# A change to a kernel

A Trainium2 kernel in raw Bass. Each change is traced through the code before it is run; then its result is given, and at the end why.

## The inputs

The reference program's inputs, by name, type and shape:

~~~text
x: float32 [50000, 128]
src: int32 [25000]
dst: int32 [25000]
edge_attr_16: float32 [25000, 16]
L0_gnn_W1: float32 [128, 256]
L0_gnn_b1: float32 [256]
L0_gnn_W2: float32 [256, 128]
L0_gnn_b2: float32 [128]
L1_gnn_w1l: float32 [128, 128]
L1_gnn_b1l: float32 [128]
L1_gnn_w1r: float32 [128, 128]
L1_gnn_w2l: float32 [128, 128]
L1_gnn_b2l: float32 [128]
L1_gnn_w2r: float32 [128, 128]
L2_gnn_lin_w: float32 [3, 128, 128]
L2_gnn_edge_w1: float32 [3, 16, 128]
L2_gnn_edge_b1: float32 [3, 128]
L2_gnn_edge_w2: float32 [3, 128, 128]
L2_gnn_edge_b2: float32 [3, 128]
L2_gnn_bias: float32 [3, 128]
L2_gnn_ln_w: float32 [3, 128]
L2_gnn_ln_b: float32 [3, 128]
L3_gnn_W_in: float32 [128, 128]
L3_gnn_a_src_in: float32 [2, 64]
L3_gnn_a_dst_in: float32 [2, 64]
L3_gnn_b_in: float32 [128]
L3_gnn_W_h: float32 [2, 128, 128]
L3_gnn_a_src_h: float32 [2, 2, 64]
L3_gnn_a_dst_h: float32 [2, 2, 64]
L3_gnn_b_h: float32 [2, 128]
L3_gnn_W_out: float32 [128, 128]
L3_gnn_a_src_out: float32 [2, 64]
L3_gnn_a_dst_out: float32 [2, 64]
L3_gnn_b_out: float32 [128]
~~~

## The kernel

This version passes the check below. Parts that the changes do not touch are left out, as marked.

~~~python
import concourse.bass as bass
from concourse import mybir
from contextlib import ExitStack
P = 128
N = 50000
E = 25000
D = 128
ED = 16
T = -(-E // P)
EP = T * P
QUADS = T // 4
QR = 4 * P
HALF = T // 2
NROW = EP + N
GW = D + 2
# ... lines 16 to 21 left out
KINDS = ["X", "C1", "C2", "S1", "S2", "LA", "LA", "LB", "GA", "GA", "GA", "GZ"]
class Steps:
    def __init__(self, sem, order, by=1, start=0, stages=KINDS, turns=QUADS):
        self.sem, self.order, self.by, self.start, self.stages, self.turns = sem, order, by, start, stages, turns
    def at(self, stage, turn, step=None):
        names = self.order.get(self.stages[stage], ())
        before = self.turns * sum(len(self.order.get(k, ())) for k in self.stages[:stage])
        k = 0 if step is None else names.index(step) + 1
        return turn * (self.by * len(names)) + (self.start + self.by * (before + k))
    def last(self, stage, turn, step):
        return self.at(stage, turn, step) - self.by * len(self.order[self.stages[stage]])
def gnn_program(nc, a, out):
# ... lines 34 to 37 left out
    with ctx:
# ... lines 39 to 46 left out
        TAB.update({s: dram(f"table{s}", (NROW, GW)) for s in (8, 9, 10, 11)})
# ... lines 48 to 59 left out
        b1l = sb("b1l", [P, 1])
        linw = sb("linw", [P, 3, D])
# ... lines 62 to 67 left out
        WX = sb("WX", [P, 4, GW + 2])
# ... lines 69 to 92 left out
        G = sb("G", [P, T, GW])
# ... lines 94 to 96 left out
        M = sb("M", [P, 4, GW])
        idx_slot = sb("idx_slot", [P, 8], i32)
        node_slot = sb("node_slot", [P, 4, 2])
        S = sb("S", [P, 8, P])
        LO = sb("LO", [1, 8, P])
        C = sb("C", [1, GW])
        OWN = sb("OWN", [P, 4, GW])
        XIN = sb("XIN", [P, 4, D])
        U = sb("U", [P, 4, D])
        GN = sb("GN", [P, 4, D])
        UT = sb("UT", [P, QR])
        OT = sb("OT", [P, QR])
        H1T = sb("H1T", [P, 2, QR])
        RO = sb("RO", [P, 4, GW])
# ... lines 111 to 131 left out
        PRO = [[lend(b * ROOM + 2560 + r * 520, 4, GW) for r in range(4)] for b in (0, 1)]
# ... lines 133 to 154 left out
        def bank(b, w=D, k=4):
            return PS[:, b, 0:k * w].rearrange("p (j c) -> p j c", j=k)
        def sums_of(h, j, w, rows=P):
            return PS[0:rows, 2 * h + j % 2, (j // 2) * GW:(j // 2) * GW + w]
        def all_sums(h, lo=0, hi=D):
            return PS[:, 2 * h:2 * h + 2, 0:2 * GW].rearrange("p b (k c) -> p k b c", k=2)[:, :, :, lo:hi]
        def by_bank(v):
            return v.rearrange("p (k b) c -> p k b c", b=2)
        def pair(b, w=GW):
            return PS[:, b:b + 2, :].rearrange("p b (j c) -> p (b j) c", j=2)[:, :, 0:w]
# ... lines 165 to 169 left out
        c_pool = sem("c_pool")
        p_set = sem("p_set")
        p_raw = sem("p_raw")
        p_fill = sem("p_fill")
        p_dve = sem("p_dve")
        p_v = sem("p_v")
        p_p = sem("p_p")
        p_va = sem("p_va")
        p_a = sem("p_a")
        p_ready = sem("p_ready")
        e_ld = sem("e_ld")
        e_split = Steps(sem("e_split"), {"E": ("high", "rest1", "mid", "rest2", "placed")}, 1, 0, ["E"], QUADS)
        e_tr = sem("e_tr")
        e_cp = sem("e_cp")
        e_st = sem("e_st")
        n_idx = sem("n_idx")
        n_val = sem("n_val")
        n_sc = [sem(f"n_sc{j}") for j in range(4)]
        n_g = [sem(f"n_g{j}") for j in range(4)]
        n_cp = sem("n_cp")
# ... lines 190 to 196 stand in the diff
        q_a = psteps("q_a", ("sd1", "g1", "gT1", "h1a", "t1", "sd2", "g2", "gT2", "h2", "rA", "sd3", "g3", "gT3",
                             "h8", "h9", "h10"))
        q_st = {t: psteps(f"q_st{t}_", (t,), 16) for t in ("t1", "t2", "t3", "t4", "t8", "t9", "t10", "t11", "out")}
        AGG = ("C1", "C2", "S1", "S2", "LA", "LB", "GA", "GZ")
        four = ("t3", "t2", "t1", "t0")
        def steps(name, order, by=1, start=0):
            return Steps(sem(name), order, by, start)
        idxed = steps("idxed", {k: ("slots",) for k in KINDS})
        gat = [steps(f"gat{j}", {k: ("rows",) for k in KINDS}, 16) for j in range(4)]
        m_free = steps("m_free", {k: four for k in ("C1", "C2", "S1", "S2", "GA", "GZ")}, 1, 4)
        sel = steps("sel", {k: four for k in AGG})
        agg = steps("agg", {k: four for k in AGG}, 1, 8)
        carry = steps("carry", {k: four for k in AGG})
        mprod = steps("mprod", {"LA": four, "LB": four, "GA": ("quad",), "GZ": ("quad",)}, 1, 4)
        own = steps("own", {k: ("rows",) for k in ("C1", "C2", "S1", "S2", "GA", "GZ")}, 16)
        xin = steps("xin", {k: ("rows",) for k in ("C2", "S2", "LB", "GZ")}, 16)
        eas = steps("eas", {k: ("attr",) for k in ("LA", "LB")}, 16)
        st_t = steps("st_t", {k: ("table",) for k in KINDS if k != "GZ"}, 16)
        st_x = steps("st_x", {k: ("rows",) for k in ("X", "C2", "S1", "S2", "LB")}, 16)
        st_o = [steps(f"st_o{j}", {"GZ": ("rows",)}, 16) for j in range(4)]
        vd = steps("vd", {
            "X": ("stats", "aggr", "rs", "nb"),
            "C1": ("own", "comb", "h1b"),
# ... lines 220 to 222 left out
            "LA": ("comb", "stats", "aggr", "rs", "nb"),
            "LB": ("comb", "stats", "aggr", "rs", "nb", "lnw", "lnb", "x", "stats2", "aggr2", "rs2", "nb2"),
            "GA": ("den", "comb", "dene", "rden", "norm"),
            "GZ": ("den", "comb", "dene", "rden", "norm", "bias", "x")})
        pd = steps("pd", {
            "C1": ("uT", "h1a", "h1b", "rows"), "S1": ("oT", "uT", "hT", "rA", "rB"), "S2": ("gT", "rows"),
            "LA": ("nT", "rows"), "LB": ("gT", "rows"), "GA": ("uT", "rows")}, 1, 4)
        ad = steps("ad", {
            "X": ("sd", "g"), "C1": ("uT", "h1a", "rows"), "C2": ("sd", "g"),
            "S1": ("oT", "uT", "hT", "rA"), "S2": ("sd", "g"),
            "LA": ("sd", "n", "nT", "rows"), "LB": ("sd", "n", "sd2", "g"),
            "GA": ("uT", "rows", "nv")})
        ad_t = steps("ad_t", {"S2": ("gT", "rows"), "LB": ("gT", "rows", "nv")})
        pd_e = steps("pd_e", {k: ("rT", "em") for k in ("LA", "LB")})
        ad_e = steps("ad_e", {k: ("rT",) for k in ("LA", "LB")})
# ... lines 238 to 247 left out
        LAST = QUADS - 1
# ... lines 249 to 252 left out
        def stage_stored(eng, s):
            for st in (st_t, st_x):
                if KINDS[s] in st.order:
                    eng.wait_ge(st.sem, st.at(s, LAST, st.order[KINDS[s]][-1]))
# ... lines 257 to 262 left out
        loads = [(w1[:, :], a["L0_gnn_W1"]), (w2[:, :, :], a["L0_gnn_W2"].rearrange("(b p) c -> p b c", p=P)),
# ... lines 264 to 266 left out
                 (b1l[:, :], a["L1_gnn_b1l"].rearrange("(p o) -> p o", o=1)),
                 (linw[:, :, :], a["L2_gnn_lin_w"].rearrange("l p c -> p l c")),
# ... lines 269 to 272 left out
                 (WX[:, 0, 0:D], a["L3_gnn_W_in"]), (WX[:, 1, 0:D], a["L3_gnn_W_h"][0]),
                 (WX[:, 2, 0:D], a["L3_gnn_W_h"][1]), (WX[:, 3, 0:D], a["L3_gnn_W_out"]),
# ... lines 275 to 293 left out
        def attention_middle(dve, v, link, s):
# ... lines 295 to 299 left out
            dve.wait_ge(m_free.sem, m_free.at(s, LAST, "t0"))
            v.tensor_copy(ES[:, :, :], G[:, :, D:GW].rearrange("p t h -> p h t")).then_inc(m_v.sem, 1)
# ... lines 302 to 385 left out
        def _(sp):
# ... lines 387 to 401 left out
            def load_x(m, b):
                if not isinstance(m, int) or m:
                    alone(sp, (q_v[b].sem, q_v[b].last(0, m, "xo")))
# ... lines 405 to 411 left out
            def keep_attention(m, b, then=None):
                for t, r in ((8, 2), (9, 3), (10, 0), (11, 1)):
                    keep(m, b, f"t{t}", (q_v[b].sem, q_v[b].at(0, m, f"r{t}")), PRO[b][r])
                    if t == 8 and then:
                        then()
                keep(m, b, "out", (q_v[b].sem, q_v[b].at(0, m, "xf")), PYT[b])
            def keep_norm(m, b, k):
                keep(m, b, f"t{2 * k - 1}", (q_a[b].sem, q_a[b].at(0, m, f"g{k}")), PGN[b])
            def keep_rows(m, b, k):
                keep(m, b, f"t{2 * k}", (q_a[b].sem, q_a[b].at(0, m, ("t1", "rA")[k - 1])), PRO[b][k - 1][:, :, 0:D])
# ... lines 422 to 462 left out
            for s, kind in STAGES[1:]:
# ... lines 464 to 469 left out
                def load(n):
                    first = isinstance(n, int) and n == 0
                    if kind in own.order:
                        used, step = {"S1": (pd, "oT")}.get(kind, (vd, "comb"))
                        sp.wait_ge(used.sem, used.at(s, n) if first else used.last(s, n, step))
                        w = GW if kind in hself.order else D
                        sp.dma_start(OWN[:, :, 0:w], quad_rows(OWN_SRC[s], quad(n))).then_inc(own.sem, 16)
                    if kind in xin.order:
                        sp.wait_ge(vd.sem, vd.at(s, n) if first else vd.last(s, n, "x"))
                        sp.dma_start(XIN[:, :, :], quad_rows(X_SRC[s], quad(n))).then_inc(xin.sem, 16)
                def store_x(n):
                    xstep = {"C2": "x", "S2": "x", "LB": "x"}.get(kind)
# ... lines 482 to 484 left out
                def store(n):
                    astep, rows = {"C2": ("g", GN[:, :, :]), "C1": ("rows", RO[:, :, 0:D]),
                                   "S1": ("rA", RO[:, :, 0:D]), "S2": ("rows", RO[:, :, 0:D]),
                                   "LA": ("rows", RO[:, :, 0:D]), "LB": ("rows", RO[:, :, :]),
                                   "GA": ("rows", RO[:, :, :])}[kind]
                    done = ad_t if kind in ad_t.order else ad
# ... lines 491 to 499 left out
                else:
                    behind = kind in ad_t.order
                    def turn(n):
                        at = n if isinstance(n, int) else 1
                        if kind in eas.order and at < LAST - 2:
# ... lines 505 to 507 left out
                        if behind and at:
                            store(n - 1)
                        store_x(n)
                        if not behind or at == LAST:
                            store(n)
                    if kind in eas.order:
# ... lines 514 to 522 left out
        def _(pool):
# ... lines 524 to 551 left out
            g.memset(GN[:, :, :], 0.0).then_inc(pd.sem, 4)
# ... lines 553 to 623 left out
            def gather_quad(s, table, idx, w, n, half):
# ... lines 625 to 629 left out
                for j in (3, 2, 1, 0):
                    free = mprod if KINDS[s] in ("LA", "LB") else m_free
# ... lines 632 to 645 left out
            for s, kind in STAGES[1:]:
                stage_stored(pool, s - 1)
                if kind not in hself.order:
                    gathers(s, TAB[s], idx_l2 if kind in ("LA", "LB") else idx_all, D)
                    continue
                gathers(s, TAB[s], idx_all, GW)
                pool.wait_ge(m_v.sem, m_v.at(0, ATTENTION.index(s), "weights"))
                def messages(n):
                    Q4 = n * (-4) + 4 * LAST
                    for h in (0, 1):
                        gh = G[:, ds(Q4, 4), 64 * h:64 * h + 64]
                        g.tensor_tensor(gh, gh, wide(PT[:, h, ds(Q4, 4)], 64), ALU.mult)
                    g.tensor_copy(G[:, ds(Q4, 4), D:GW],
                                  PT[:, 0:2, ds(Q4, 4)].rearrange("p h j -> p j h")).then_inc(mprod.sem, 1)
# ... lines 660 to 675 left out
                messages(0)
                with pool.Fori(0, LAST) as n:
                    messages(n + 1)
# ... lines 679 to 683 left out
        def _(dve):
# ... lines 685 to 746 left out
            for l in range(4):
                for k in (0, 1):
                    link(v.tensor_tensor(avt, WX[:, l, 0:D], av[2 * l + k], ALU.mult))
                    link(v.tensor_reduce(WX[:, l, D + 2 * k:D + 2 * k + 2], avt.rearrange("p (h c) -> p h c", h=2),
# ... lines 751 to 800 left out
            def norm_coef(q, m, b, k):
                dve.wait_ge(q_a[b].sem, q_a[b].at(0, m, f"sd{k}"))
                v.reciprocal(PRS[b], PSD[b]).then_inc(q.sem, 1)
                dve.wait_ge(q.sem, q.at(0, m, f"rs{k}"))
                v.scalar_tensor_tensor(PNB[b], PMV[b][:, :, 0], -1.0, PRS[b], ALU.mult, ALU.mult).then_inc(q.sem, 1)
            def step_b(m, b, ins, name):
                ins.then_inc(q_v[b].sem, 1)
                dve.wait_ge(q_v[b].sem, q_v[b].at(0, m, name))
            def sums1(m, b):
                dve.wait_ge(q_ld[b].sem, q_ld[b].at(0, m, "x"))
                norm_sums(q_v[b], m, b, PXT[b], 1)
            def sums2(m, b):
                dve.wait_ge(q_a[b].sem, q_a[b].at(0, m, "t1"))
                step_b(m, b, v.tensor_tensor(PXT[b], PXT[b], PRO[b][0][:, :, 0:D], ALU.add), "x1")
                norm_sums(q_v[b], m, b, PXT[b], 2)
            def sums3(m, b):
# ... lines 817 to 819 left out
                step_b(m, b, v.tensor_tensor(PYT[b], bank(4 * b + 3), on4(b2l_r[:, :]), ALU.add), "y")
                step_b(m, b, v.scalar_tensor_tensor(PXT[b], PYT[b], 0.0, PXT[b], ALU.max, ALU.add), "yx")
                norm_sums(q_v[b], m, b, PXT[b], 3)
            def convolution(m, b):
                dve.wait_ge(q_a[b].sem, q_a[b].at(0, m, "g1"))
                v.tensor_tensor(PXT[b], PXT[b], on4(b2_r[:, :]), ALU.add).then_inc(q_v[b].sem, 1)
            def hidden(m, b):
                dve.wait_ge(q_p[b].sem, q_p[b].at(0, m, "h1b"))
                v.tensor_scalar(PHT[b][:, 1, :], PS[:, 4 * b + 2, :], b1[:, 1:2], 0.0, ALU.add,
                                ALU.max).then_inc(q_v[b].sem, 1)
            def constant(m, b):
                dve.wait_ge(q_a[b].sem, q_a[b].at(0, m, "g2"))
                v.tensor_tensor(PXT[b], PXT[b], on4(c2_r[:, :]), ALU.add).then_inc(q_v[b].sem, 1)
            def out_bias(m, b):
                dve.wait_ge(q_a[b].sem, q_a[b].at(0, m, "g3"))
                v.tensor_tensor(PYT[b], PXT[b], on4(gout_r[:, :]), ALU.add).then_inc(q_v[b].sem, 1)
            def attention(m, b, *tables):
                for t in tables:
                    r = t - 10 if t > 9 else t - 6
                    before = {8: "t8", 9: "t9", 10: "t2", 11: "t4"}[t]
# ... lines 840 to 842 left out
                    v.tensor_copy(PRO[b][r], pair(4 * b + 2)).then_inc(q_v[b].sem, 1)
                    if t == 11:
                        alone(dve, (q_v[b].sem, q_v[b].at(0, m, "r11")))
                        v.tensor_tensor(PYT[b], PYT[b], PRO[b][1][:, :, 0:D], ALU.add).then_inc(q_v[b].sem, 1)
# ... lines 847 to 850 left out
                for j in range(4):
                    dve.wait_ge(gat[j].sem, gat[j].at(0, m, "rows"))
                for j in range(4):
                    i = v.bn_stats(stat[:, j, :], M[:, j, 0:D])
                x_step(m, i, "stats")
                for j in range(4):
                    i = v.bn_aggr(mv[:, j, :], stat[:, j, :])
                i.then_inc(vd.sem, 1)
            def x_coef(m):
                dve.wait_ge(ad.sem, ad.at(0, m, "sd"))
                x_step(m, v.reciprocal(rs[:, :], sd[:, :]), "rs")
                v.scalar_tensor_tensor(nb[:, :], mv[:, :, 0], -1.0, rs[:, :], ALU.mult, ALU.mult).then_inc(vd.sem, 1)
            def plain(m):
                at = m if isinstance(m, int) else 1
                if at:
                    out_bias(m - 1, 1)
                sums1(m, 0)
                if at:
                    attention(m - 1, 1, 8)
                norm_coef(q_v[0], m, 0, 1)
# ... lines 871 to 884 stand in the diff
                norm_coef(q_v[1], m, 1, 2)
                sums3(m, 0)
                constant(m, 1)
                norm_coef(q_v[0], m, 0, 3)
                sums3(m, 1)
                out_bias(m, 0)
                attention(m, 0, 8)
                norm_coef(q_v[1], m, 1, 3)
                attention(m, 0, 9, 10, 11)
            plain(0)
            with dve.Fori(1, PLAIN_TURNS) as m:
                plain(m)
            out_bias(PLAIN_TURNS - 1, 1)
            attention(PLAIN_TURNS - 1, 1, 8, 9, 10, 11)
            dve.wait_ge(n_cp, QUADS)
            pos, degs = node_src[:, :, 0], node_src[:, :, 1]
            v.tensor_copy(te4[:, :], idx_src[:, :])
            link(v.tensor_scalar(te2[:, :], pos, 0.0, None, ALU.is_lt))
            link(v.scalar_tensor_tensor(te3[:, :], te4[:, :], float(EP + 1), te2[:, :], ALU.add, ALU.mult))
            link(v.tensor_tensor(idx_all[:, :], pos, te3[:, :], ALU.add))
# ... lines 905 to 931 left out
            def messages(s, n, h):
                dve.wait_ge(pd_e.sem, pd_e.at(s, n, "em"))
                for j in (3, 2, 1, 0):
                    dve.wait_ge(gat[j].sem, gat[j].at(s, n, "rows"))
                    v.scalar_tensor_tensor(MP[:, 4 * h + j, :], M[:, j, 0:D], wl2[:, ds(n * (-4) + (4 * LAST + j), 1)],
                                           bank(5)[:, j, :], ALU.mult, ALU.add).then_inc(mprod.sem, 1)
# ... lines 938 to 955 left out
            def aggregated(s, n):
                dve.wait_ge(agg.sem, agg.at(s, n, "t0"))
                dve.wait_ge(carry.sem, carry.at(s, n, "t0"))
            def over4(v_):
                return v_.unsqueeze(1).unsqueeze(1).to_broadcast([P, 2, 2, D])
            def finish(s, kind, n, h, ahead):
                Q4 = n * (-4) + 4 * LAST
                s3, s2, s1, s0 = ahead
                A, U4 = all_sums(h), by_bank(U[:, :, :])
                if kind in ("C1", "C2"):
                    dve.wait_ge(own.sem, own.at(s, n, "rows"))
                    ins = v.tensor_tensor(OWN[:, :, 0:D], OWN[:, :, 0:D], wide(dis2[:, ds(Q4, 4)], D), ALU.mult)
                    if kind == "C1":
                        step(s, n, ins, "own")
                        dve.wait_ge(pd.sem, pd.last(s, n, "uT"))
# ... lines 971 to 975 left out
                if kind == "C1":
# ... lines 977 to 979 left out
                    dve.wait_ge(pd.sem, pd.at(s, n, "h1b"))
# ... lines 981 to 988 left out
                elif kind == "S1":
                    dve.wait_ge(pd.sem, pd.last(s, n, "uT"))
# ... lines 991 to 994 left out
                    dve.wait_ge(pd.sem, pd.at(s, n, "rB"))
                    dve.wait_ge(st_x.sem, st_x.at(s, n))
                    v.tensor_tensor(RB[:, :, :], bank(4), on4(b2l_r[:, :]), ALU.add).then_inc(vd.sem, 1)
# ... lines 998 to 1008 left out
                elif kind in ("LA", "LB"):
                    if kind == "LA":
# ... lines 1011 to 1015 left out
                else:
                    aggregated(s, n)
                    ps = PT[:, 2:4, ds(Q4, 4)].rearrange("p h j -> p j h")
                    v.tensor_tensor(by_bank(den[:, :, :]), all_sums(h, D, GW), by_bank(ps), ALU.add).then_inc(vd.sem, 1)
                    dve.wait_ge(hself.sem, hself.at(s, n, "own"))
                    if kind == "GA":
                        dve.wait_ge(pd.sem, pd.last(s, n, "uT"))
# ... lines 1023 to 1031 left out
                    else:
                        step(s, n, i, "norm", s0)
# ... lines 1034 to 1039 left out
                dve.wait_ge(ad.sem, ad.at(s, n, "n"))
                step(s, n, v.tensor_tensor(U[:, :, :], U[:, :, :], on4(lnw_r[:, :]), ALU.mult), "lnw")
                step(s, n, v.tensor_tensor(U[:, :, :], U[:, :, :], on4(lnb_r[:, :]), ALU.add), "lnb")
                dve.wait_ge(xin.sem, xin.at(s, n, "rows"))
                dve.wait_ge(st_x.sem, st_x.at(s, n))
                dve.wait_ge(ad.sem, ad.last(s, n, "g"))
                step(s, n, v.scalar_tensor_tensor(RB[:, :, :], U[:, :, :], 0.0, XIN[:, :, :], ALU.max, ALU.add), "x")
                sums(s, n, RB, "2")
                coef(s, n, "2")
            for s, kind in STAGES:
                if kind == "X":
                    continue
                if kind in hself.order:
                    with dve.Fori(0, QUADS) as n:
                        Q4 = n * (-4) + 4 * LAST
                        for j in (3, 2, 1, 0):
                            dve.wait_ge(gat[j].sem, gat[j].at(s, n, "rows"))
                            v.tensor_copy(G[:, ds(Q4 + j, 1), :], M[:, j:j + 1, :]).then_inc(m_free.sem, 1)
                    attention_middle(dve, v, link, s)
                def quad(n, h, s=s, kind=kind):
# ... lines 1060 to 1069 stand in the diff
                if kind in ("LA", "LB"):
                    messages(s, 0, 0)
                    messages(s, 1, 1)
                quad(0, 0)
                with dve.Fori(0, LAST // 2 - 1) as m:
                    quad(m * 2 + 1, 1)
                    quad(m * 2 + 2, 0)
                quad(LAST - 1, 1)
                quad(LAST, 0)
        @block.tensor
        def _(pe):
            def turn(o, i):
                k = i.shape[0]
                return nc.tensor.transpose(o, i, ident[0:k, 0:k])
            def mm(o, l, r, start=True, stop=True):
                return nc.tensor.matmul(o, l, r, start=start, stop=stop)
            pe.wait_ge(c_pool, 5)
            pe.wait_ge(p_v, 1)
            for c, (lo, hi) in enumerate(((0, 1), (1, 2), (2, 6), (6, 8), (8, 9))):
                for b in (0, 1):
# ... lines 1090 to 1109 left out
            def rows4(o, hT, w):
                for j in range(4):
                    i = mm(o[:, j, :], hT[:, P * j:P * j + P], w)
                return i
            def turned(m, b, k):
                if k == 1 and not (isinstance(m, int) and m == 0):
                    pe.wait_ge(q_v[b].sem, q_v[b].at(0, m))
                pe.wait_ge(q_a[b].sem, q_a[b].at(0, m, f"g{k}"))
                turn4(PS[:, 4 * b], PGN[b]).then_inc(q_p[b].sem, 1)
                pe.wait_ge(q_a[b].sem, q_a[b].at(0, m, f"gT{k}"))
            def convolutions(m, b):
                turned(m, b, 1)
                mm(PS[:, 4 * b + 1], w1[:, 0:P], PTT[b]).then_inc(q_p[b].sem, 1)
                mm(PS[:, 4 * b + 2], w1[:, P:2 * P], PTT[b]).then_inc(q_p[b].sem, 1)
                pe.wait_ge(q_a[b].sem, q_a[b].at(0, m, "h1a"))
                pe.wait_ge(q_v[b].sem, q_v[b].at(0, m, "h1b"))
                for j in range(4):
                    for k in (0, 1):
                        i = mm(bank(4 * b + 3)[:, j, :], PHT[b][:, k, P * j:P * j + P], w2[:, k, :], k == 0, k == 1)
                i.then_inc(q_p[b].sem, 1)
            def sage(m, b):
                turned(m, b, 2)
                mm(PS[:, 4 * b + 1], w1r[:, :], PTT[b]).then_inc(q_p[b].sem, 1)
                pe.wait_ge(q_a[b].sem, q_a[b].at(0, m, "h2"))
                rows4(bank(4 * b + 2), PHT[b][:, 0, :], w2l[:, :]).then_inc(q_p[b].sem, 1)
                rows4(bank(4 * b + 3), PHT[b][:, 0, :], w2r[:, :]).then_inc(q_p[b].sem, 1)
            def attention(m, b):
                turned(m, b, 3)
                for l, hT, at in ((0, PTT[b], None), (1, PHT[b][:, 0, :], "h8"), (2, PHT[b][:, 1, :], "h9"),
# ... lines 1139 to 1141 left out
                    if l < 3:
                        mm(PS[:, 4 * b + 1], WX[:, l, 0:D], hT).then_inc(q_p[b].sem, 1)
                    if l:
                        pe.wait_ge(q_v[b].sem, q_v[b].at(0, m, f"r{7 + l}"))
                    rows4(pair(4 * b + 2), hT, WX[:, l, 0:GW]).then_inc(q_p[b].sem, 1)
# ... lines 1147 to 1161 left out
            for b in (0, 1):
                pe.wait_ge(q_v[b].sem, q_v[b].at(0, PLAIN_TURNS - 1, "xf"))
            def edge_hidden(s, n):
                pe.wait_ge(eas.sem, eas.at(s, n, "attr"))
                mm(PS[:, 4, :], ew1[:, s - 5, :], eat[:, :]).then_inc(pd_e.sem, 1)
            def edge_terms(s, n):
                l = s - 5
                pe.wait_ge(ad_e.sem, ad_e.at(s, n, "rT"))
                pe.wait_ge(mprod.sem, mprod.at(s, n))
                mm(PS[:, 5, :], ones_row[:, :], eb2[:, l, :, :].rearrange("p j c -> p (j c)"), True, False)
                for j in range(4):
                    i = mm(bank(5)[:, j, :], H1T[:, 0, P * j:P * j + P], ew2[:, l, :], False, j == 3)
                i.then_inc(pd_e.sem, 1)
            def tile(s, n, h, j):
                kind = KINDS[s]
                w = GW if kind in hself.order else D
                if j == 3:
                    if kind in hself.order:
                        pe.wait_ge(mprod.sem, mprod.at(s, n, "quad"))
                    pe.wait_ge(vd.sem, vd.at(s, n, "comb") - 2 * len(vd.order[kind]))
                A = sums_of(h, j, w)
                slot = 4 * h + j
                pe.wait_ge(sel.sem, sel.at(s, n, f"t{j}"))
                if kind in hself.order:
                    mm(A, S[:, slot, :], G[:, ds(n * (-4) + (4 * LAST + j), 1), :].rearrange("p t c -> p (t c)"), True, False)
                elif kind in ("LA", "LB"):
                    pe.wait_ge(mprod.sem, mprod.at(s, n, f"t{j}"))
                    mm(A, S[:, slot, :], MP[:, slot, :], True, False)
                else:
                    pe.wait_ge(gat[j].sem, gat[j].at(s, n, "rows"))
                    mm(A, S[:, slot, :], M[:, j, 0:D], True, False).then_inc(m_free.sem, 1)
                pe.wait_ge(carry.sem, carry.at(s, n) + (3 - j))
# ... lines 1194 to 1220 stand in the diff
                elif kind == "S1":
                    pe.wait_ge(own.sem, own.at(s, n, "rows"))
                    turn4(PS[:, 5], OWN[:, :, 0:D]).then_inc(pd.sem, 1)
# ... lines 1224 to 1258 stand in the diff
            def tail_turn(s, n):
                pe.wait_ge(ad.sem, ad.at(s, n, "g"))
                if KINDS[s] == "LB":
                    pe.wait_ge(ad_t.sem, ad_t.at(s, n))
                turn4(PS[:, 6 if KINDS[s] == "LB" else 4], GN).then_inc(pd.sem, 1)
            def tail_rows(s, n):
                pe.wait_ge(ad_t.sem, ad_t.at(s, n, "gT"))
                if KINDS[s] == "S2":
                    rows4(bank(7), OT[:, :], linw[:, 0, :]).then_inc(pd.sem, 1)
                else:
                    rows4(pair(6, GW + 2), OT[:, :], WX[:, 0, :]).then_inc(pd.sem, 1)
            for s, kind in STAGES:
                if kind == "X":
                    continue
                pe.wait_ge(vd.sem, vd.at(s, 0))
                pe.wait_ge(ad.sem, ad.at(s, 0))
                pe.wait_ge(ad_t.sem, ad_t.at(s, 0))
                if kind in hself.order:
                    attention_turns(pe, turn, s)
                def quad(n, h, s=s, kind=kind):
                    at = n if isinstance(n, int) else 1
# ... lines 1280 to 1296 stand in the diff
                if kind in ("LA", "LB"):
                    edge_hidden(s, 0)
                    edge_terms(s, 0)
                    edge_hidden(s, 1)
                tile(s, 0, 0, 3)
                if kind in ("LA", "LB"):
                    edge_terms(s, 1)
                for j in (2, 1, 0):
                    tile(s, 0, 0, j)
                quad(0, 0)
                with pe.Fori(0, LAST // 2 - 1) as m:
                    quad(m * 2 + 1, 1)
                    quad(m * 2 + 2, 0)
                quad(LAST - 1, 1)
                quad(LAST, 0)
        @block.scalar
        def _(act):
            def f(o, i, fn, **kw):
                return nc.scalar.activation(o, i, fn, **kw)
            nc.scalar.preload_act_table(ACT.Sqrt)
# ... lines 1317 to 1320 left out
            def norm(m, b, k, before):
                act.wait_ge(q_v[b].sem, q_v[b].at(0, m, f"aggr{k}"))
                f(PSD[b], PMV[b][:, :, 1], ACT.Sqrt, bias=eps[:, :]).then_inc(q_a[b].sem, 1)
            def apply(m, b, k, st):
                act.wait_ge(q_v[b].sem, q_v[b].at(0, m, f"nb{k}"))
# ... lines 1326 to 1329 left out
            def applied(m, b, k):
                st = q_st["t1" if k == 2 else "t3"][b]
                apply(m, b, k, (st.sem, st.at(0, m, st.order["P"][0]) if k > 1 else st.at(0, m)))
            def turned(m, b, k):
                act.wait_ge(q_p[b].sem, q_p[b].at(0, m, f"gT{k}"))
                f(PTT[b], PS[:, 4 * b, :], ACT.Copy).then_inc(q_a[b].sem, 1)
            def hidden(m, b, name, to, bias):
                act.wait_ge(q_p[b].sem, q_p[b].at(0, m, name))
                f(PHT[b][:, to, :], PS[:, 4 * b + 1, :], ACT.Relu, bias=bias).then_inc(q_a[b].sem, 1)
            def convolved(m, b):
                act.wait_ge(q_p[b].sem, q_p[b].at(0, m, "t1"))
                st = q_st["t10"][b]
                act.wait_ge(st.sem, st.at(0, m))
                f(PRO[b][0][:, :, 0:D], bank(4 * b + 3), ACT.Copy).then_inc(q_a[b].sem, 1)
            def sampled(m, b):
# ... lines 1345 to 1347 left out
                act.wait_ge(q_v[b].sem, q_v[b].at(0, m))
                f(PRO[b][1][:, :, 0:D], bank(4 * b + 2), ACT.Copy).then_inc(q_a[b].sem, 1)
            def attention(m, b, *layers):
                for l in layers:
                    hidden(m, b, f"h{8 + l}", l % 2, gb_c[:, l:l + 1])
            def plain(m):
                at = m if isinstance(m, int) else 1
                if at:
                    turned(m - 1, 1, 3)
                    attention(m - 1, 1, 0)
                norm(m, 0, 1, None)
                if at:
                    attention(m - 1, 1, 1)
                applied(m, 0, 1)
                if at:
                    attention(m - 1, 1, 2)
                turned(m, 0, 1)
                norm(m, 1, 1, None)
                hidden(m, 0, "h1a", 0, b1[:, 0:1])
                applied(m, 1, 1)
                convolved(m, 0)
                act.wait_ge(vd.sem, vd.at(0, m, "aggr"))
                f(sd[:, :], mv[:, :, 1], ACT.Sqrt, bias=eps[:, :]).then_inc(ad.sem, 1)
                turned(m, 1, 1)
                norm(m, 0, 2, None)
# ... lines 1373 to 1378 stand in the diff
                    i = f(GN[:, j, :], M[:, j, 0:D], ACT.Relu, scale=rs[:, j:j + 1], bias=nb[:, j:j + 1])
                i.then_inc(ad.sem, 1)
                act.wait_ge(e_tr, m + 1)
# ... lines 1382 to 1391 stand in the diff
                hidden(m, 1, "h2", 0, b1l[:, 0:1])
                applied(m, 0, 3)
                sampled(m, 1)
                turned(m, 0, 3)
                attention(m, 0, 0)
                norm(m, 1, 3, None)
                attention(m, 0, 1)
                applied(m, 1, 3)
                attention(m, 0, 2)
            plain(0)
            with act.Fori(1, PLAIN_TURNS) as m:
                plain(m)
            turned(PLAIN_TURNS - 1, 1, 3)
            attention(PLAIN_TURNS - 1, 1, 0, 1, 2)
            act.wait_ge(p_va, 2)
            f(te3[:, :], te3[:, :], ACT.Sqrt)
            f(te4[:, :], te4[:, :], ACT.Sqrt).then_inc(p_a, 1)
            def sqrts(s, n, k=""):
                act.wait_ge(vd.sem, vd.at(s, n, "aggr" + k))
                f(sd[:, :], mv[:, :, 1], ACT.Sqrt, bias=eps[:, :]).then_inc(ad.sem, 1)
# ... lines 1412 to 1417 left out
                act.wait_ge(pd_e.sem, pd_e.at(s, n, "rT"))
                f(H1T[:, 0, :], PS[:, 4, :], ACT.Relu, bias=eb1[:, s - 5:s - 4]).then_inc(ad_e.sem, 1)
            def carried(s, n, h, *tiles):
                w = GW if KINDS[s] in hself.order else D
                for j in tiles:
                    act.wait_ge(agg.sem, agg.at(s, n, f"t{j}"))
                    f(C[:, 0:w], sums_of(h, j, w, 1), ACT.Copy).then_inc(carry.sem, 1)
            def finish(s, kind, n, ahead):
                Q4 = n * (-4) + 4 * LAST
                def out_rows():
                    act.wait_ge(st_t.sem, st_t.at(s, n))
                    act.wait_ge(pd.sem, pd.at(s, n, "rA" if kind == "S1" else "rows"))
                    f(RO[:, :, 0:D], bank(7), ACT.Copy).then_inc(ad.sem, 1)
                if kind == "C2":
                    ahead(3, 2, 1)
                    sqrts(s, n)
                    ahead(0)
                    act.wait_ge(st_t.sem, st_t.at(s, n))
                    scaled(s, n, ACT.Relu)
                elif kind == "C1":
# ... lines 1438 to 1446 stand in the diff
                    f(OT[:, :], PS[:, 5, :], ACT.Copy).then_inc(ad.sem, 1)
# ... lines 1448 to 1472 stand in the diff
                    sqrts(s, n)
                    scaled(s, n, ACT.Identity, "", U, U)
                    ahead(2, 1, 0)
# ... lines 1476 to 1485 stand in the diff
                    attention_rows(s, n, ad)
            def attention_rows(s, n, done):
                Q4 = n * (-4) + 4 * LAST
                act.wait_ge(st_t.sem, st_t.at(s, n))
                act.wait_ge(pd.sem, pd.at(s, n, "rows"))
                f(RO[:, :, :], pair(6), ACT.Copy).then_inc(done.sem, 1)
                f(NV[:, :, ds(Q4, 4)].rearrange("p k j -> p j k"), pair(6, GW + 2)[:, :, D:GW + 2],
                  ACT.Copy).then_inc(done.sem, 1)
            def tail_turned(s, n):
                act.wait_ge(pd.sem, pd.at(s, n, "gT"))
                f(OT[:, :], PS[:, 6 if KINDS[s] == "LB" else 4, :], ACT.Copy).then_inc(ad_t.sem, 1)
            def tail_out(s, n):
                if KINDS[s] == "S2":
                    act.wait_ge(st_t.sem, st_t.at(s, n))
                    act.wait_ge(pd.sem, pd.at(s, n, "rows"))
                    f(RO[:, :, 0:D], bank(7), ACT.Copy).then_inc(ad_t.sem, 1)
                else:
                    attention_rows(s, n, ad_t)
            for s, kind in STAGES:
                if kind == "X":
                    continue
                if kind in hself.order:
                    attention_exp(act, f, s)
                def quad(n, h, s=s, kind=kind):
                    at = n if isinstance(n, int) else 1
                    edge = kind in ("LA", "LB")
                    behind = kind in ad_t.order
                    def next_tiles(*tiles):
                        for j in tiles:
                            if at < LAST:
                                carried(s, n + 1, 1 - h, j)
# ... lines 1517 to 1528 stand in the diff
                    edge_relu(s, 0)
                    edge_relu(s, 1)
                carried(s, 0, 0, 3, 2, 1, 0)
                quad(0, 0)
                with act.Fori(0, LAST // 2 - 1) as m:
                    quad(m * 2 + 1, 1)
                    quad(m * 2 + 2, 0)
                quad(LAST - 1, 1)
                quad(LAST, 0)
_INS = ["x", "src", "dst", "edge_attr_16", "L0_gnn_W1", "L0_gnn_b1", "L0_gnn_W2", "L0_gnn_b2",
        "L1_gnn_w1l", "L1_gnn_b1l", "L1_gnn_w1r", "L1_gnn_w2l", "L1_gnn_b2l", "L1_gnn_w2r",
        "L2_gnn_lin_w", "L2_gnn_edge_w1", "L2_gnn_edge_b1", "L2_gnn_edge_w2", "L2_gnn_edge_b2",
        "L2_gnn_bias", "L2_gnn_ln_w", "L2_gnn_ln_b", "L3_gnn_W_in", "L3_gnn_a_src_in", "L3_gnn_a_dst_in",
        "L3_gnn_b_in", "L3_gnn_W_h", "L3_gnn_a_src_h", "L3_gnn_a_dst_h", "L3_gnn_b_h", "L3_gnn_W_out",
        "L3_gnn_a_src_out", "L3_gnn_a_dst_out", "L3_gnn_b_out"]
def kernel(**inputs):
    import numpy as _np
    import concourse.bacc as _bacc
    from concourse.bass_utils import run_bass_kernel_spmd as _run
    nc = _bacc.Bacc("TRN2", target_bir_lowering=False, num_devices=1)
# ... lines 1549 to 1557 left out
~~~

## The check

Each version is built for the chip and then run in the instruction-level simulator with its race detector on. The run must end, and the outputs must be finite and agree with the reference within bounds. A version can fail by a data race, a semaphore race, a deadlock, NaN or inf, wrong values, a read of memory that it has not written, or a refusal by the build. The simulator fills memory that was never written with NaN and refuses most reads of bytes that still belong to an earlier tile.

## Change 1, to the kernel above

~~~diff
--- before.py
+++ after.py
@@ -190,7 +190,7 @@
         def psteps(name, order, by=1):
             return [Steps(sem(f"{name}{b}"), {"P": order}, by, 0, ["P"], PLAIN_TURNS) for b in (0, 1)]
         q_ld = psteps("q_ld", ("x",), 16)
-        q_v = psteps("q_v", ("stats1", "aggr1", "rs1", "nb1", "xb", "h1b", "x1", "stats2", "aggr2", "rs2", "nb2",
+        q_v = psteps("q_v", ("stats1", "aggr1", "rs1", "nb1", "h1b", "xb", "x1", "stats2", "aggr2", "rs2", "nb2",
                              "xc", "y", "yx", "stats3", "aggr3", "rs3", "nb3", "xo", "r8", "r9", "r10", "r11", "xf"))
         q_p = psteps("q_p", ("gT1", "h1a", "h1b", "t1", "gT2", "h2", "rA", "rB", "gT3", "h8", "r8", "h9", "r9",
                              "h10", "r10", "r11"))
@@ -871,14 +871,14 @@
                 if at:
                     attention(m - 1, 1, 9, 10, 11)
                 sums1(m, 1)
+                hidden(m, 0)
+                norm_coef(q_v[1], m, 1, 1)
                 convolution(m, 0)
-                norm_coef(q_v[1], m, 1, 1)
-                hidden(m, 0)
                 x_sums(m)
                 sums2(m, 0)
+                hidden(m, 1)
+                norm_coef(q_v[0], m, 0, 2)
                 convolution(m, 1)
-                norm_coef(q_v[0], m, 0, 2)
-                hidden(m, 1)
                 x_coef(m)
                 sums2(m, 1)
                 constant(m, 0)
@@ -1060,10 +1060,10 @@
                     more = not isinstance(n, int) or n < LAST - 1
                     ahead = [(lambda j=j: select(s, n + 2, h, j)) if more else (lambda: None) for j in (3, 2, 1, 0)]
                     finish(s, kind, n, h, ahead)
+                    if more and kind in ("LA", "LB"):
+                        messages(s, n + 2, h)
                     if kind == "LB":
                         finish_lb(s, n)
-                    if more and kind in ("LA", "LB"):
-                        messages(s, n + 2, h)
                 for n in (0, 1):
                     for j in (3, 2, 1, 0):
                         select(s, n, n, j)
@@ -1194,27 +1194,23 @@
                 mm(A, LO[:, slot, :], C[:, 0:w], False, True).then_inc(agg.sem, 1)
             def finish(s, kind, n, ahead):
                 t3, t2, t1, t0 = ahead
-                def half_rows(o, hT, w, js):
-                    for j in js:
-                        i = mm(o[:, j, :], hT[:, P * j:P * j + P], w)
-                    return i
                 if kind == "C1":
                     t3()
                     pe.wait_ge(vd.sem, vd.at(s, n, "comb"))
                     turn4(PS[:, 4], U).then_inc(pd.sem, 1)
+                    t2()
                     pe.wait_ge(ad.sem, ad.at(s, n, "uT"))
                     mm(PS[:, 5, :], w1[:, 0:P], UT[:, :]).then_inc(pd.sem, 1)
-                    t2()
                     mm(PS[:, 6, :], w1[:, P:2 * P], UT[:, :]).then_inc(pd.sem, 1)
+                    t1()
                     pe.wait_ge(ad.sem, ad.at(s, n, "h1a"))
                     pe.wait_ge(vd.sem, vd.at(s, n, "h1b"))
                     for j in range(4):
                         for k in (0, 1):
                             i = mm(bank(7)[:, j, :], H1T[:, k, P * j:P * j + P], w2[:, k, :], k == 0, k == 1)
                         if j == 1:
-                            t1()
+                            t0()
                     i.then_inc(pd.sem, 1)
-                    t0()
                 elif kind == "C2":
                     for t in ahead:
                         t()
@@ -1224,35 +1220,33 @@
                     t3()
                     pe.wait_ge(vd.sem, vd.at(s, n, "comb"))
                     turn4(PS[:, 4], U).then_inc(pd.sem, 1)
+                    t2()
                     pe.wait_ge(ad.sem, ad.at(s, n, "uT"))
                     mm(PS[:, 6, :], w1l[:, :], UT[:, :], True, False)
                     mm(PS[:, 6, :], w1r[:, :], OT[:, :], False, True).then_inc(pd.sem, 1)
-                    t2()
+                    t1()
                     pe.wait_ge(ad.sem, ad.at(s, n, "hT"))
                     rows4(bank(7), H1T[:, 0, :], w2l[:, :]).then_inc(pd.sem, 1)
-                    t1()
+                    t0()
                     rows4(bank(4), H1T[:, 0, :], w2r[:, :]).then_inc(pd.sem, 1)
-                    t0()
                 elif kind == "LA":
                     t3()
                     t2()
+                    t1()
                     pe.wait_ge(ad.sem, ad.at(s, n, "n"))
                     turn4(PS[:, 6], GN).then_inc(pd.sem, 1)
-                    t1()
+                    t0()
                     pe.wait_ge(ad.sem, ad.at(s, n, "nT"))
-                    half_rows(bank(7), OT[:, :], linw[:, s - 4, :], (0, 1))
-                    t0()
-                    half_rows(bank(7), OT[:, :], linw[:, s - 4, :], (2, 3)).then_inc(pd.sem, 1)
+                    rows4(bank(7), OT[:, :], linw[:, s - 4, :]).then_inc(pd.sem, 1)
                 elif kind == "GA":
                     t3()
                     t2()
+                    t1()
                     pe.wait_ge(vd.sem, vd.at(s, n, "norm"))
                     turn4(PS[:, 4], U).then_inc(pd.sem, 1)
-                    t1()
+                    t0()
                     pe.wait_ge(ad.sem, ad.at(s, n, "uT"))
-                    half_rows(pair(6, GW + 2), OT[:, :], WX[:, s - 7, :], (0, 1))
-                    t0()
-                    half_rows(pair(6, GW + 2), OT[:, :], WX[:, s - 7, :], (2, 3)).then_inc(pd.sem, 1)
+                    rows4(pair(6, GW + 2), OT[:, :], WX[:, s - 7, :]).then_inc(pd.sem, 1)
                 else:
                     for t in ahead:
                         t()
@@ -1280,17 +1274,18 @@
                     edge = kind in ("LA", "LB")
                     def next_tile(j):
                         if at < LAST:
-                            if j == 0 and edge and at < LAST - 1:
-                                edge_terms(s, n + 2)
                             tile(s, n + 1, 1 - h, j)
                             if j == 3 and edge and at < LAST - 1:
                                 edge_hidden(s, n + 2)
+                            if j == (2 if kind == "LB" else 1) and edge and at < LAST - 1:
+                                edge_terms(s, n + 2)
                             if j == 2 and kind in ad_t.order and at:
+                                tail_turn(s, n - 1)
+                            if j == 0 and kind in ad_t.order and at:
                                 tail_rows(s, n - 1)
-                    if kind in ad_t.order and at:
-                        tail_turn(s, n - 1)
                     finish(s, kind, n, [lambda j=j: next_tile(j) for j in (3, 2, 1, 0)])
                     if kind in ad_t.order and at == LAST:
+                        tail_turn(s, n - 1)
                         tail_rows(s, n - 1)
                         tail_turn(s, n)
                         tail_rows(s, n)
@@ -1373,6 +1368,10 @@
                 hidden(m, 1, "h1a", 0, b1[:, 0:1])
                 applied(m, 0, 2)
                 convolved(m, 1)
+                turned(m, 0, 2)
+                norm(m, 1, 2, None)
+                hidden(m, 0, "h2", 0, b1l[:, 0:1])
+                applied(m, 1, 2)
                 act.wait_ge(vd.sem, vd.at(0, m, "nb"))
                 act.wait_ge(st_t.sem, st_t.at(0, m))
                 for j in range(4):
@@ -1382,10 +1381,6 @@
                 act.wait_ge(e_st, m * 16)
                 f(eat[:, :].rearrange("c (p j) -> c j p", j=4), PS[:, 5, :].rearrange("c (j p) -> c j p", j=4),
                   ACT.Copy).then_inc(e_cp, 1)
-                turned(m, 0, 2)
-                norm(m, 1, 2, None)
-                hidden(m, 0, "h2", 0, b1l[:, 0:1])
-                applied(m, 1, 2)
                 sampled(m, 0)
                 turned(m, 1, 2)
                 norm(m, 0, 3, None)
@@ -1438,9 +1433,10 @@
                     ahead(3)
                     act.wait_ge(pd.sem, pd.at(s, n, "uT"))
                     f(UT[:, :], PS[:, 4, :], ACT.Copy).then_inc(ad.sem, 1)
+                    ahead(2)
                     act.wait_ge(pd.sem, pd.at(s, n, "h1a"))
                     f(H1T[:, 0, :], PS[:, 5, :], ACT.Relu, bias=b1[:, 0:1]).then_inc(ad.sem, 1)
-                    ahead(2, 1, 0)
+                    ahead(1, 0)
                     out_rows()
                 elif kind == "S1":
                     act.wait_ge(pd.sem, pd.at(s, n, "oT"))
@@ -1448,25 +1444,26 @@
                     ahead(3)
                     act.wait_ge(pd.sem, pd.at(s, n, "uT"))
                     f(UT[:, :], PS[:, 4, :], ACT.Copy).then_inc(ad.sem, 1)
+                    ahead(2)
                     act.wait_ge(pd.sem, pd.at(s, n, "hT"))
                     f(H1T[:, 0, :], PS[:, 6, :], ACT.Relu, bias=b1l[:, 0:1]).then_inc(ad.sem, 1)
-                    ahead(2, 1, 0)
+                    ahead(1, 0)
                     out_rows()
                 elif kind == "S2":
-                    ahead(3, 2, 1)
+                    ahead(3, 2)
                     sqrts(s, n)
-                    ahead(0)
+                    ahead(1, 0)
                     scaled(s, n, ACT.Relu)
                 elif kind == "LA":
                     l = s - 5
-                    ahead(3)
+                    ahead(3, 2)
                     sqrts(s, n)
-                    ahead(2)
+                    ahead(1)
                     scaled(s, n, ACT.Identity, "", U)
+                    ahead(0)
                     act.wait_ge(pd.sem, pd.at(s, n, "nT"))
                     f(OT[:, :], PS[:, 6, :], ACT.Relu, scale=lnw_c[:, l:l + 1],
                       bias=lnb_c[:, l:l + 1]).then_inc(ad.sem, 1)
-                    ahead(1, 0)
                     out_rows()
                 elif kind == "LB":
                     ahead(3)
@@ -1476,10 +1473,10 @@
                     sqrts(s, n, "2")
                     scaled(s, n, ACT.Relu, "2")
                 elif kind == "GA":
-                    ahead(3, 2)
+                    ahead(3, 2, 1)
                     act.wait_ge(pd.sem, pd.at(s, n, "uT"))
                     f(OT[:, :], PS[:, 4, :], ACT.Relu, bias=gb_c[:, s - 8:s - 7]).then_inc(ad.sem, 1)
-                    ahead(1, 0)
+                    ahead(0)
                 else:
                     ahead(3, 2, 1, 0)
                 if kind == "GA":
@@ -1517,12 +1514,13 @@
                             if j == 3 and edge and at < LAST - 1:
                                 edge_relu(s, n + 2)
                             if j == 2 and behind and 0 < at < LAST:
-                                tail_out(s, n - 1)
-                    if behind and at:
-                        tail_turned(s, n - 1)
+                                tail_turned(s, n - 1)
                     finish(s, kind, n, next_tiles)
                     if behind and at == LAST:
+                        tail_turned(s, n - 1)
+                    if behind and at:
                         tail_out(s, n - 1)
+                    if behind and at == LAST:
                         tail_turned(s, n)
                         tail_out(s, n)
                 if kind in ("LA", "LB"):
~~~

### Trace

1. Hunks in order.
 - `q_v` names: `h1b` before `xb`.
 - DVE `plain`: `hidden`, `norm_coef`, `convolution` reordered.
 - DVE `quad`: LB `messages(n+2)` now before `finish_lb`.
 - PE `finish`: the calls t1 and t0 are moved in C1, S1, LA and GA, and t2 in C1 and S1. `half_rows` becomes `rows4` (banks 6 and 7).
 - PE `quad`: `edge_terms` runs after tile 2 (LB) or 1 (LA). `tail_turn(n-1)` runs after tile 2 and `tail_rows(n-1)` after tile 0, or both after `finish` at LAST (GN, OT, banks 4, 6, 7).
 - ACT `plain`: four norm-2 and `h2` calls move before the GN and `eat` work.
 - ACT `finish`: `ahead` calls moved.
 - ACT `quad`: `tail_turned(n-1)` moves into tile 2 and `tail_out(n-1)` after `finish`; at LAST both come after `finish`.

2. Does the `q_v` order match the issue order? For b=0, DVE issues `nb1`, then `hidden(m, 0)` (h1b), then `convolution(m, 0)` (xb), then `sums2` (x1). For b=1 it issues `nb1`, `hidden(m, 1)`, `convolution(m, 1)`, then `sums2(m, 1)`. The h1b count is start + 5 and xb is 6, as the table now says. `hidden(m, 0)` needs PE `h1b`, which needs ACT `gT1` of buffer 0. ACT issues that before anything that needs `norm_coef(q_v[1], m, 1, 1)`. No cycle appears.

3. Can ACT's moved calls in `plain` cycle? `applied(m, 1, 2)` waits for `nb2` of buffer 1, made after `x_coef(m)` and `constant(m, 0)`. `x_coef` needs `sd`, and `constant` needs `g2` of buffer 0; ACT issued both earlier. The `eat` copy from bank 5 still precedes `hidden(m, 1, "h2")`, which is where bank 5 is next used. PE's placement of the edge transpose is left out. Both placements around `sage(m, 0)` have their ACT partner issued, so the printed lines give no deadlock.

4. C1, with n=0 and tiles of turn 1. PE runs t3, uT, t2, h1a, h1b, t1, then waits for `ad` h1a. ACT runs `ahead(3)`, UT, `ahead(2)`, H1T, `ahead(1, 0)`. Tile 1 needs carry +2, which ACT has given after `ahead(2)`. ACT's `ahead(2)` needs agg t2, issued before PE's h1a matmul. t0 inside the bank 7 loop needs carry +3 from `ahead(1)`, whose agg t1 is already issued. It writes banks 0 to 3, so no accumulation group in bank 7 is disturbed. S1 follows the same count.

5. LA: PE runs t3, t2, t1 before the wait for `n`, and ACT runs `ahead(3, 2)`, `sqrts`, `ahead(1)`, `scaled`. Carry for tile 1 comes from `ahead(3, 2)`, so PE passes. `edge_terms(n+2)` needs `edge_relu(n+2)`, issued after carried tile 3, and mprod of n+1, issued by DVE in the previous quad. GA: `ahead(3, 2, 1)` before OT matches PE's t3, t2, t1. The `rows4` substitution issues the same four matmuls and one increment. These close.

6. LB: `messages(n+2)` waits for `em`, issued by PE after tile 2 of n+1. Tile 2 needs carry +1, from `ahead(3)`, and its mprod and sel were made in earlier quads. Nothing PE does before that needs `finish_lb(n)`: `tail_turn(n-1)` needs only g(n-1). No cycle.

7. Tail, middle turn n=5, S2. PE's `tail_turn(4)` waits for g(4) and reads GN. ACT in `finish(5)` runs `ahead(3, 2)`; at j==2 `tail_turned(4)` waits for `pd` gT(4). Only then does `scaled(s, 5, ACT.Relu)` write GN. The read of GN(4) is ordered before the write of GN(5). `tail_rows(4)` waits for ad_t gT(4), a count which includes rows(3), so bank 7 has been read. LB's second `scaled` also follows the j==2 call, since `ahead(3)` and the remaining tiles come before it. Each middle turn is closed.

8. Could SP stall, with `tail_out(n-1)` now after `finish(n)`? SP's `store(n-1)` waits for ad_t, while DVE's x(n) needs the `st_x` of n-1, issued in SP's turn n-1. The position of `load` is left out (498 to 507), and no printed line shows a cycle.

9. Last turn, n = LAST = 48 (T=196, QUADS=49). Does anything order PE's read of GN(47) before ACT's write of GN(48)? On PE, `next_tile` does nothing because `at < LAST` is false, so `tail_turn(s, 47)` comes after `finish(48)`. It waits for `ad.at(s, 47, "g")`, then transposes GN and increments pd. On ACT, `0 < at < LAST` is false, so no `tail_turned(47)` runs inside `finish(48)`. ACT runs `sqrts(s, 48)` and `scaled(s, 48, ACT.Relu)`, writing GN, and only afterwards reaches `tail_turned(s, n - 1)` with its wait for gT(47). The removed lines `if behind and at: tail_turned(s, n - 1)` before `finish` had supplied that wait at LAST too.

10. Is there an indirect chain? `scaled` depends on vd nb(48), from DVE. DVE's x(48) in the printed LB code waits for xin, st_x, `ad.last(g)` and ad n, all from SP or ACT. Its agg waits concern tiles of turn 48, which PE issued during quad 47, before `tail_turn(47)`. SP's `store_x(47)` precedes `store(47)`, so `st_x.at(s, 48)` does not include the tail. ACT's own waits for agg or carry are absent at LAST. None of these comes after PE's transpose. DVE's S2 lines (998 to 1008) and the body of `scaled` (1412 to 1417) are left out. The C2 branch puts its GN guard outside `scaled`, and LA relies on its nT wait, so printed use puts reuse waits in the caller.

11. What does the missing order mean? The engines run their own streams and meet only through semaphores, as the Trainium skill's architecture overview states. PE reading GN(47) and ACT overwriting GN with turn 48 are then unordered accesses to the same SBUF bytes. PE would often be early enough, so values may come out right, but that is timing and not an order. S2 meets it first, and LB repeats it with its second `scaled`.

12. Weighing: the reordered counts and handshakes close. The one open place is GN at the last turn of S2 and of LB, met whatever the values are. The forecast is a race report on GN between PE's transpose of turn 47 and ACT's activation of turn 48. The remaining doubt is an unseen wait in `scaled` or in DVE's S2 lines.

Verdict before the run: it fails with a data race (chance of passing: 23 in 100).

### Result

The version failed with a data race.

~~~text
RaceCondition: Single-core race (core 0)
WRITE(GN) without proper synchronization with prior op READ(GN) which is PE instruction #8635, but this WRITE is only synchronized with PE instructions through #8634.
Prior Instruction I-9638 :  PE Matmult wait:S[ad]>=635 out=[dt.float32@PS_set+2048:[[4096, 128], [1, 128]]] in=[dt.float32@ident_set:[[128, 128], [1, 128]], dt.float32@GN_set:[[512, 128], [1, 128]]] start_tensor_calc=True stop_tensor_calc=True is_transpose=True tile_size=(128, 128) tile_position=(0, 0) 
Current Instruction I-12589 : ACT Activation wait:S[vd]>=1127 out=[dt.float32@GN_set:[[512, 128], [1, 128]]] in=[dt.float32@RB_set:[[512, 128], [1, 128]], dt.float32@nb_set:[[4, 128], [1, 1]], dt.float32@rs_set:[[4, 128], [1, 1]], 0] func=ActivationFunctionType.Relu 
~~~

## Trying a fix

Step 9 found this: `S[ad]>=635` is 539 + 47·2 + 2, so g(47), and `PS_set+2048` is bank 4, S2's transpose. ACT's GN write, waiting on `S[vd]>=1127`, is turn 48's. The repair runs `tail_turned(s, n - 1)` before `finish` at LAST, for LB too.

~~~diff
--- before.py
+++ after.py
@@ -1516,7 +1516,7 @@
                             if j == 2 and behind and 0 < at < LAST:
                                 tail_turned(s, n - 1)
-                    finish(s, kind, n, next_tiles)
                     if behind and at == LAST:
                         tail_turned(s, n - 1)
+                    finish(s, kind, n, next_tiles)
                     if behind and at:
                         tail_out(s, n - 1)
~~~

ACT now waits for gT(47) before it writes GN(48). At LAST PE's tile calls are empty and its S2 and LB branch of `finish` has no wait, so the transpose needs only g(47) and, for LB, the reads of turn 46, all issued by then; no cycle forms. Every count keeps its order on `ad_t`. The doubt is a second fault in LA, LB or the attention stages, which the first run never reached. Chance of passing: 88 in 100.

The patched version passed the check.

The pass confirms that ACT's wait alone is enough: PE's transpose may stay behind its empty tile calls at LAST. The one moved call covers S2 and LB and cures the fault. It gives up only the late `tail_turned(s, n - 1)` at LAST; `tail_out` stays after `finish`. The check was run in the simulator and not on a chip. The check found no other fault in the patched version.

## Why change 1 failed

The deciding rule is from the Trainium skill's architecture overview: engines synchronise only through semaphores, and unsynced access to shared memory is a real hazard. So ACT's write of `GN` needs a wait for PE's last read of it.

Before the change, `tail_turned(s, n - 1)` stood before `finish` on every turn after the first, LAST included, and its wait for gT(n-1) protected `GN`. The change put that call after `finish` at LAST, so ACT wrote `GN` for turn 48 with no wait for PE's read of turn 47.

A chip is exposed too, since nothing orders the two accesses there either; neither version was run on one.

The trace in hindsight. The forecast before the run was right. Step 9 decided it, naming the engines, buffer and turns; step 10 searched for an indirect chain and found none.

Two details are false. Step 8: "is left out (498 to 507)"; the omitted ranges there are 491 to 499 and 505 to 507, and the lines between are printed. Step 6: "`tail_turn(n-1)` needs only g(n-1)"; for LB it also waits for `ad_t.at(s, n - 1)`, the tail steps through turn n-2, and it runs after `edge_terms`, not before. Neither wait needs `finish_lb(n)`, so the step's conclusion stands.

Steps 3, 8 and 10 leaned on left-out lines. The message settles step 10's doubt: no unseen wait in `scaled` or DVE's S2 code ordered the pair. The patched version keeps the `plain` order and the placement of `tail_out` after `finish`, so the doubts of steps 3 and 8 close in the simulator. Step 11's repeat in LB was not reached by the failing run, and no run shows it alone; the patched version covers both kinds through `behind`.

To carry over. When a handshake moves into a per-tile callback that is skipped on the last turn, check at that turn that the buffer's next write still follows the wait for its last reader.
